# A change to a kernel

A Trainium2 kernel in raw Bass. Each change is traced through the code before it is run; then its result is given, and at the end why.

## The inputs

From the reference program:

~~~python
kernel_name = 'mk_macaron_d1_jaxref_r8_c5fa5e'
_drawn_inputs = setup_inputs
def setup_inputs(seed: int=0):
    np.random.seed(seed)
    _w = jnp.asarray
    def _L0_attn_setup():
        import jax, jax.numpy as jnp
        import numpy as np
        import math
        T = 0.28
        EPS = 1e-06
        D_MODEL = 128
        N_HEADS = 16
        D_K = D_MODEL // N_HEADS
        def compute_radius(t, epsilon):
            raw = math.sqrt(4.0 * t * math.log(1.0 / epsilon))
            return max(int(math.ceil(raw * 2.0)), 1)
        RADIUS = compute_radius(T, EPS)
        WIN = RADIUS + 1
        key = jax.random.key(seed)
        ks = jax.random.split(key, 5)
        B, S = (2, 512)
        x = jax.random.normal(ks[0], (B, S, D_MODEL), dtype=jnp.float32)
        scale = 1.0 / math.sqrt(D_MODEL)
        Wq = jax.random.normal(ks[1], (D_MODEL, D_MODEL), dtype=jnp.float32) * scale
        Wk = jax.random.normal(ks[2], (D_MODEL, D_MODEL), dtype=jnp.float32) * scale
        Wv = jax.random.normal(ks[3], (D_MODEL, D_MODEL), dtype=jnp.float32) * scale
        Wo = jax.random.normal(ks[4], (D_MODEL, D_MODEL), dtype=jnp.float32) * scale
        return {'x': x, 'Wq': Wq, 'Wk': Wk, 'Wv': Wv, 'Wo': Wo}
    _L0_attn_in = _L0_attn_setup()
    def _L0_ffn_setup():
        import jax, jax.numpy as jnp
        import numpy as np
        D = 128
        H = 512
        E = 8
        K = 2
        B, S = (4, 256)
        key = jax.random.key(seed)
        ks = jax.random.split(key, 8)
        def lin(k, fan_in, shape):
            bound = 1.0 / np.sqrt(fan_in)
            return jax.random.uniform(k, shape, jnp.float32, -bound, bound)
        return {'x': jax.random.normal(ks[0], (B, S, D), jnp.float32), 'Wg': lin(ks[1], D, (D, E)), 'bg': lin(ks[2], D, (E,)), 'W1': lin(ks[3], D, (E, D, H)), 'b1': lin(ks[4], D, (E, H)), 'W2': lin(ks[5], H, (E, H, D)), 'b2': lin(ks[6], H, (E, D))}
    _L0_ffn_in = _L0_ffn_setup()
    _d = {'L0_attn_x': _L0_attn_in['x'], 'L0_attn_Wq': _L0_attn_in['Wq'], 'L0_attn_Wk': _L0_attn_in['Wk'], 'L0_attn_Wv': _L0_attn_in['Wv'], 'L0_attn_Wo': _L0_attn_in['Wo'], 'L0_ffn_Wg': _L0_ffn_in['Wg'], 'L0_ffn_bg': _L0_ffn_in['bg'], 'L0_ffn_W1': _L0_ffn_in['W1'], 'L0_ffn_b1': _L0_ffn_in['b1'], 'L0_ffn_W2': _L0_ffn_in['W2'], 'L0_ffn_b2': _L0_ffn_in['b2']}
    _x0 = _d['L0_attn_x']
    _d['L0_attn_x'] = jax.random.normal(jax.random.fold_in(jax.random.key(seed), 1), (32, 256, 128), dtype=_x0.dtype)
    del _x0
    return _d
def setup_inputs(seed=0):
    import zlib
    import numpy as np
    out = dict(_drawn_inputs(seed))
    spreads = {}
    factors = {'L0_ffn_bg': 4.247, 'L0_ffn_b1': 8.0, 'L0_ffn_b2': 6.171}
    for name, (base, spread) in spreads.items():
        noise = np.random.default_rng([zlib.crc32(name.encode()), seed]).standard_normal(out[name].shape)
        drawn = base * np.exp(spread * noise) if base else spread * noise
        out[name] = jnp.asarray(drawn.astype(out[name].dtype))
    for name, factor in factors.items():
        out[name] = (out[name] * factor).astype(out[name].dtype)
    return out
~~~

## The kernel

This version passes the check below. Parts that the changes do not touch are left out, as marked.

~~~python
from contextlib import ExitStack
import concourse.bass as bass
from concourse import mybir
F32 = mybir.dt.float32
F16 = mybir.dt.float16
BF16 = mybir.dt.bfloat16
I32 = mybir.dt.int32
U32 = mybir.dt.uint32
ALU = mybir.AluOpType
ACT = mybir.ActivationFunctionType
X = mybir.AxisListType.X
P = 128
D = 128
E = 8
H = 512
HC = H // P
HEADS = 16
DK = D // HEADS
RADIUS = 8
W = RADIUS + 1
HALO = 4
SCORE_SCALE = 1.0 / (2.0 * 0.28)
LN_EPS = 1e-5
WS = 64.0
LOW = -1e30
J = 16
C = 4
JC = J // C
CH = 8
JH = J // CH
KV = J + RADIUS
SLOT_TILE = 256
SPARE = 10
TAIL = P
ROW = 288
Q = 4
JQ = J // Q
IDS = 8
Y_LAG = 2
H_RING = 6
DMA = 16
SPLITS = (((0,), (1,), (2,), (3,)), ((0, 1), (2,), (3,)))
LOADS = 4
SUMMED_BY_DVE = (1, 3, 5, 7)
BURST = 4
B2_LO = 32
ROOT_START = 1597463007.0
EARLY_END = (1, 0)
LATE_BEGIN = (4, 24)
AHEAD = (1, 1, 1)
PE_ORDER = (
    "rrrrrrrrrrrrrrrrrrerrrrrrrrreeeeeeeeeeeeeeeeeeeeeeeeeeeeeeeeeeeeeerreeeeeeeerrrrrrreeeeeeeeeeeeeeeeeeeeeeeeeee"
    "reeeeeeeeeeeeeeeeeeeeeeeeeeeeeeeeeeeeeeeeeeeeeeeeeeeeeeeepepeeeepepeeeepeeepepeeepeeeepeepeepeepeeepepepaaaaaa"
    "pepepaapepeeeeeeeeeeeeeeeaaaeeeeeeeeeeeeeeeeeeeaeeeeeeeeeeeeeeeeeeeeeeaeaaeepepaapappeepepeaapaaeaaapepaaeaape"
    "aaapepaapaapepaapeaapreaaaaerprpeereeeeeereereereaeereereaeeeeeaeereeaeeeeeeeeeeeeeeeeeaeeeeeaeeeeaappapapepep"
    "epepaaaapapapappaapaapaaapaapaapppaaaaaaraaeeeereeeeeeeerereeeereeereeeeaaeeaeereeareeeeereeaeeereaaaaaaaaaaaa"
    "aapaappaaapppaappaapppppppppaaaepapraaaeeaeeeeepeeereeeeeeereeeeeeerererererereeeeeeereeaaaeeaeeeeeeeeeeeeeeea"
    "eeeeeeeeaeeeaeaaaeeeeeeaaeaaeaaaeeeaaeaaeaaaeeeeeaaeaaeeeeeeeeerererrerereererereeeeeereeeeeeeeeeeeeeeeeeeeeee"
    "eeeeeeeeeeeeeeeeeeeeeeeeeeeeeeeeeeeeeeeeeeeeeeeeeeeeeeeeeeeeeeeeeeeeeeeeeeeeeeeeeeeeeeeeeeeeeeeeeeeeeeeeeeeeee"
    "eeeeeeeeeeeeeeeeeeeeeeeeeeeeeeeeeeeeeeeeeeeeeeeeeeeeeeeeeeeeeeeeeeeeeeeeeeeee"
)
DVE_ORDER = (
    "rrrrrrrhrrrhrrhhrrrrrrrrrrrhhrrrrrrrhhrhrhrrrhhrrrrrrrererreeeehhhheerrrrherererrrerrereeeeerrrrerererrerhhhee"
    "eeeppehheeppeppepeeeeeehheeeeeeaaaaahaeaaahhheaeaeaaeaaeaaeaeaeppeaaheaeaeppeppeapeaaaahaaeaaaaaeaaaaahaaeaaaa"
    "haaarrareaaaahhaaaeaaeaeaeaeaeaeaearaeraraepperrehhaeaappeppepaahhaaeaaaaaaahhaaaaaaaaaaaaaaarraaraaeahhaaeaea"
    "aeaaeaeaaeaeaeaaeaeaearererereaaaarahhappaaaaappapphphaaaaaarahaaahraarrraarrrraraaahahaaeaaeaaeaeaaeaaearerre"
    "rrrhhrareraerraeraaeehheaaaaeaaeaaaeaaaaaaaeaaahhaaaeaarrereheererrerrrrerherherrhreeeeeeeeeeeehheeeehheeeeeep"
    "peeppeeeeeeeeeeeeeeepepeepepeepepeepepeeeeeeeeeeepppp"
)
ACT_ORDER = (
    "rrrrrrrrrhhrrrrrrrrrrrrrrrherrrrhrrrrrrrrhrheeeeeerreeereerreereereeerheeheerreeeeerrrheeeeeereeeeeeeeeeeeheee"
    "eeeeeeeeheeeeeeeeeeeeeppeeeppppeepppeepppeeppheeppepepepeepeppephppephppaeeeeeeeeheeeeeeeeeeeeheeeeeeaeeeeeaap"
    "peeppppppppppeeppaapppeaeappppaappepprrrrehhrrrrrprparpeeereerereerreeeeeereeeeeeeeeeeeaaaeeeehppppppppppppppe"
    "eaappphppppaapppaapppprrrhrrhrrrreeeraeeerereereereeereereeaeeaaraahppaapppppphppppppaapppppppppppeprrrhrrhrrr"
    "eereepaeerpeeeeereeererrrereeeereeeeeeeeeeeaheeaeeeaeeeeaaeeaaeeeheeaaeeerrrhrrrrrreereerrrrerereereheeeeeeeee"
    "eeeeeeeeeeeeeeeheeeeeeeeeeeheeeeeeeeeeeeeeeeeeeeeeeeeeeeeeeeeeeeeeeeeeeeeeeeeeeeeeeeeeeeeeeeeeeeeeeeeeee"
)
POOL_ORDER = (
    "sssssyysyysyyyyyyyyyyyyyysyyyyyysyyyyyyyyyysyyyyyyyyysysysyyyyysyyyyyyyyyysyyysyyyyyyyyyyyyyssssssssyyyyyyyyyy"
    "yyyyyyyyyyssssssssyyyyyyyysyysyyyysyyyssssyyyyyysyyyyyysyyyyyyyyyyysssyyyyyyyyyyyysyyyyyysssyyyyyyyyyyyyyyyyyy"
    "yyyyyyyyyyyy"
)
SP_ORDER = (
    "tttttttttttttttttttttttttttttyyttttyytttttttttttttttttttttttyytttyyttttttttttttttttttyyttttyytttttttttttttttyy"
    "yytttttttttttttttttttttttttttttttttttttttttttttttttttttyytttyytttyttttttttttttyytttyytttyyytttyytttytttttyyyyy"
    "yyy"
)
def take_turns(order, **streams):
    for name in order:
        next(streams[name], None)
    for stream in streams.values():
        for _ in stream:
            pass
class Steps:
    def __init__(self, eng, sem):
        self.eng, self.sem, self.n = eng, sem, 0
    def did(self, ins):
        ins.then_inc(self.sem, 1)
        self.n += 1
    def settle(self):
        if self.n:
            self.eng.wait_ge(self.sem, self.n)
class Tile:
    def __init__(self, p, at, n_wide, first_of_part, first_in_map):
        self.p, self.at = p, at
        self.halves = 2 if at < n_wide[p] else 1
        self.slots, self.per = self.halves * P, HC // self.halves
        self.in_map = first_in_map[p] + at
        self.n = first_of_part[p] + at
        self.u = 0
        self.ring, self.par = self.n % 4, self.n % 2
        self.begins_late = self.n > 0 and at == 0
        self.stage = 0 if (p, at) < EARLY_END else 2 if (p, at) >= LATE_BEGIN else 1
        self.ahead = AHEAD[self.stage]
class Banks:
    def __init__(self, *rings):
        self.rings, self.uses, self.turns, self.last = rings, [], [0] * len(rings), {}
    def use(self, stage):
        ring = self.rings[stage]
        bank = ring[self.turns[stage] % len(ring)]
        self.turns[stage] += 1
        n = len(self.uses)
        self.uses.append((bank, self.last.get(bank, 0)))
        self.last[bank] = n + 1
def macaron(nc, x, Wq, Wk, Wv, Wo, Wg, bg, W1, b1, W2, b2, out):
    B, S, _ = x.shape
    N = B * S
    G = N // (P * J)
    PARTS = [gs for parts in SPLITS for gs in parts]
    PASS = [f for f, parts in enumerate(SPLITS) for _ in parts]
    NP = len(PARTS)
    GROUP = P * J
    TILES = G * J
    UNITS = [(2 * GROUP * len(gs) - E) // P + E for gs in PARTS]
    WIDE = [(n - E) // 2 for n in UNITS]
    HT = [n - w for n, w in zip(UNITS, WIDE)]
    FIRST = [sum(HT[:p]) for p in range(NP)]
    IN_MAP = [sum(-(-n // LOADS) * LOADS for n in HT[:p]) for p in range(NP)]
    MAP = IN_MAP[-1] + -(-HT[-1] // LOADS) * LOADS
    NT = sum(HT)
    HT_MAX = max(HT)
    REGION = [GROUP * len(gs) + TAIL for gs in PARTS]
    SLOTS = [E * n + SPARE * P for n in REGION]
    PART_OF = [[p for p in range(NP) if PASS[p] == f and g in PARTS[p]][0] for f in range(2) for g in range(G)]
    LOW_SEQ = S // J
    ALL_TILES = [Tile(p, at, WIDE, FIRST, IN_MAP) for p in range(NP) for at in range(HT[p])]
# ... lines 147 to 149 left out
    def y_moves(place, n):
        return DMA * sum(t.halves for t in ALL_TILES[:n] if t.n % IDS == place)
    x_sorted = [nc.dram_tensor(f"x_sorted{p}", [SLOTS[p], ROW // 2], F32, kind="Internal").ap() for p in range(NP)]
    y_pairs = nc.dram_tensor("y_pairs", [2 * N, D], F32, kind="Internal").ap()
# ... lines 154 to 156 left out
    with ExitStack() as ctx:
        def sb(name, shape, dt):
            return ctx.enter_context(nc.sbuf_tensor(name, shape, dt))
        def sem(name):
            return ctx.enter_context(nc.semaphore(name))
        def sems(name, n):
            return [sem(f"{name}{i}") for i in range(n)]
        x_sb = sb("x_sb", [P, TILES * D], F32)
        BLOCKS = E * HC
# ... lines 166 to 216 left out
        earlier = sb("earlier", [P, (E + 1) * E], F32)
        starts = sb("starts", [1, 2, E + 1], F32)
        steps = sb("steps", [1, 2, E + 1], F32)
        region = sb("region", [P, NP, E + 1], F32)
        row_off = sb("row_off", [1, 2 * (E + 1) + 1], F32)
        row_ids = sb("row_ids", [P, TILES * 2], I32)
# ... lines 223 to 225 left out
        tile_row = sb("tile_row", [1, MAP], I32)
        row_ends = sb("row_ends", [1, NP * E], I32)
        no_rows = sb("no_rows", [P, 1, ROW // 2], F32)
        xn_at = ([xn_r[:]] + [prod[:, i].rearrange("p j w d -> p (j w) d")[:, 0:J] for i in range(2)]
                 + [xn_r[:]] * (G + 1))
        XN_LAST = 3
# ... lines 232 to 239 left out
            def __init__(self, p):
                e1, n = E + 1, HT[p]
                flat, rest = xnT_r[0:1].rearrange("o k j n -> o (k j n)"), onehot[0:1].rearrange("o j k e -> o (j k e)")
                self.sums = flat[:, 0:2 * e1 * E].rearrange("o (k e f) -> o k e f", k=2, e=e1)
                self.begun = flat[:, 0:e1 * n].rearrange("o (e n) -> o e n", n=n)
                self.unit, self.expert, self.expert2, self.row, self.row2 = (rest[:, k * n:(k + 1) * n] for k in range(5))
        bank = [ctx.enter_context(nc.psum_tensor(f"bank{i}", [P, 512], F32)) for i in range(8)]
# ... lines 247 to 252 left out
        PREPS = len(prep_bank)
        def y_bank(t):
            return bank[y_banks.uses[t.n][0]][:, 0:t.halves * D].rearrange("p (i d) -> p i d", i=t.halves)
        def slots_of(t):
            return xsT[:, t.ring, 0:2 * t.slots].rearrange("p (s n) -> p s n", s=2)
        def h_part(t, b):
            return h_f[:, (t.u + b) % H_RING].rearrange("p (c n) -> p c n", n=t.slots)
        turn_bank = bank[5][:, 0:2 * P]
        def logit_bank(q):
            return bank[6][:, 0:J * E] if q < G else bank[5][:, 2 * P:2 * P + J * E]
        def rank_bank(q):
            return bank[6][:, J * E:(2 * J + 1) * E] if q < G else bank[5][:, 0:(J + 1) * E]
# ... lines 265 to 283 left out
        quads_ready = sem("quads_ready")
        gate_diff = sem("gate_diff")
        gate_exped = sem("gate_exped")
        gates_ready = sem("gates_ready")
        chosen_ready = sem("chosen_ready")
        rank_ready = sem("rank_ready")
        hi_ready = sem("hi_ready")
        hl_ready = sem("hl_ready")
        slots_ready = sem("slots_ready")
        rows_scattered = sems("rows_scattered", 2)
        plan_ready = sem("plan_ready")
        ends_ready = sem("ends_ready")
        tails_cleared = sems("tails_cleared", NP)
        y_loaded = sems("y_loaded", C)
        y_last_loaded = sems("y_last_loaded", len(PARTS[-1]) * C)
# ... lines 299 to 322 left out
        route_step = sem("route_step")
        prep_step = sem("prep_step")
        attend_step = sem("attend_step")
        N_CONSTS = 9
        POOL_STEPS = 21 + NP
        SCATTERS = J * DMA
        def sums_before(g, c):
            return g * (CH - len(SUMMED_BY_DVE)) + sum(k not in SUMMED_BY_DVE for k in range(c))
        def xt(t, n=1):
            return x_sb[:, t * D:(t + n) * D]
        def carry_waits(eng):
            eng.sem_inc(waits_carried)
        PAIRS = J // 2
        QUADS = J // 4
        class Norm:
            def __init__(self, kind):
                self.stats = sb(f"stats_{kind}", [P, PAIRS, 6], F32)
                self.var = sb(f"var_{kind}", [P, J], F32)
                self.bits = sb(f"bits_{kind}", [P, J], I32)
                self.square = sb(f"square_{kind}", [P, J], F32)
                self.rstd = sb(f"rstd_{kind}", [P, J], F32)
                self.shift = sb(f"shift_{kind}", [P, J], F32)
                self.ready = sem(f"norm_ready_{kind}")
                self.xn_ready = sem(f"xn_ready_{kind}")
        norm_r, norm_p = Norm("r"), Norm("p")
        def experts_of(engine, t):
            n = min(LOADS, HT[t.p] - t.at)
            return nc.values_load_multi_w_load_instructions(
                tile_expert[0:1, t.in_map:t.in_map + n], engines=[engine], min_val=0, max_val=E - 1,
                skip_runtime_bounds_check_because="the plan sums at most E - 1 marks of 0 or 1 to each")[1]
        block = ctx.enter_context(nc.Block())
        @block.sync
        def _(sp):
            sp.dma_start(xt(0, J // 2), x_v[0][:, 0:J // 2 * D]).then_inc(x_begun, DMA)
            sp.dma_start(xt(J // 2, J // 2), x_v[0][:, J // 2 * D:]).then_inc(x_loaded, DMA)
            for dst, src in ((wg_sb[:], Wg), (bg_bc[:], bg.rearrange("(o e) -> o e", o=1).to_broadcast([P, E])),
                             (b1_rows, b1.rearrange("e (c p) -> (e c) p", p=P)),
                             (qk_stage[:, 0:D], Wq), (qk_stage[:, D:], Wk), (wqkv[:, 2 * D:], Wv), (wo_sb[:], Wo),
                             (b2_stage[0:1, :], b2.rearrange("(o e) d -> o (e d)", o=1)),
                             (b2_stage[B2_LO:B2_LO + 1, :], b2.rearrange("(o e) d -> o (e d)", o=1))):
                sp.dma_start(dst, src).then_inc(consts_loaded, DMA)
            for g in range(1, G):
                sp.wait_ge(x_loaded, g * DMA)
                sp.dma_start(x_sb[:, g * J * D:(g + 1) * J * D], x_v[g]).then_inc(x_loaded, DMA)
                if g == 1:
                    sp.dma_start(w_stage.rearrange("p (e c) d -> p e (c d)", e=E),
                                 W1.rearrange("e d h -> d e h")).then_inc(w_loaded, DMA)
                    sp.dma_start(w2_sb[:].rearrange("p (e c) d -> p e c d", e=E),
                                 W2.rearrange("e (c p) d -> p e c d", p=P)).then_inc(w2_loaded, DMA)
            def clear_tails(p):
                sp.wait_ge(ends_ready, p + 1)
                for e in range(E):
                    at = p * E + e
                    row = sp.value_load(row_ends[0:1, at:at + 1], min_val=0, max_val=SLOTS[p] - TAIL)
                    sp.dma_start(x_sorted[p][bass.ds(row, TAIL), :].rearrange("(p i) c -> p i c", p=P),
                                 no_rows[:].to_broadcast([P, TAIL // P, ROW // 2])).then_inc(tails_cleared[p], DMA)
            def rows_sorted(p):
                sp.wait_ge(tails_cleared[p], (1 + E) * DMA)
                sp.wait_ge(plan_ready, p + 1)
                for r in range(2):
                    sp.wait_ge(rows_scattered[r], (PASS[p] * G + PARTS[p][-1] + 1) * SCATTERS)
            def load_x(t):
                row = sp.value_load(tile_row[0:1, t.in_map:t.in_map + 1], min_val=0, max_val=SLOTS[t.p] - t.slots)
                if t.n >= 4:
                    sp.wait_ge(h_done, ALL_TILES[t.n - 3].u)
                sp.dma_start_transpose(out=slots_of(t), in_=x_sorted[t.p].bitcast(F16)[bass.ds(row, t.slots), 0:2 * D]
                                       ).then_inc(xsT_loaded[t.ring], DMA)
                if t.n >= IDS:
                    sp.wait_ge(y_scattered[t.n % IDS], y_moves(t.n % IDS, t.n - IDS + 1))
                sp.dma_start(tile_ids[:, t.n % IDS, 0:t.halves],
                             x_sorted[t.p][bass.ds(row, t.slots), D:D + 2].rearrange("(i p) c -> p i c", i=t.halves)
                             ).then_inc(ids_loaded[t.n % IDS], DMA)
            def clear_spare(p):
                sp.dma_start(x_sorted[p][E * REGION[p]:, :].rearrange("(p n) c -> p n c", p=P),
                             no_rows[:].to_broadcast([P, SPARE, ROW // 2])).then_inc(tails_cleared[p], DMA)
            sp.wait_ge(pool_step, POOL_STEPS)
            clear_spare(0)
            def tiles():
                for t in ALL_TILES:
                    if t.at == 0:
                        clear_tails(t.p)
                        rows_sorted(t.p)
                    load_x(t)
                    if t.at == LOADS and t.p + 1 < NP:
                        clear_spare(t.p + 1)
                    yield
            def load_y(f, g):
                p = PART_OF[f * G + g]
                if g == PARTS[p][0]:
                    for s in range(IDS):
                        sp.wait_ge(y_scattered[s], y_moves(s, FIRST[p] + HT[p]))
                for c in range(C):
                    use = (f * G + g) * C + c
                    if use >= 2:
                        sp.wait_ge(combined, use - 1)
                    sp.dma_start(y_in[:, c % 2 * JC:(c % 2 + 1) * JC].rearrange("p j k d -> p (j k d)"),
                                 y_v[g][:, c * (2 * JC * D):(c + 1) * (2 * JC * D)]).then_inc(y_loaded[c], DMA)
                    yield
            def load_last(g):
                at = PARTS[-1].index(g)
                if at == 0:
                    for s in range(IDS):
                        sp.wait_ge(y_scattered[s], y_moves(s, NT))
                    sp.wait_ge(attn_added, G * CH)
                for c in range(C):
                    sp.dma_start(y_last[:, at, c * JC:(c + 1) * JC].rearrange("p j k d -> p (j k d)"),
                                 y_v[g][:, c * (2 * JC * D):(c + 1) * (2 * JC * D)]).then_inc(y_last_loaded[at * C + c], DMA)
                    yield
            def results():
                for g in range(G):
                    yield from load_y(0, g)
                for p in range(len(SPLITS[0]), NP - 1):
                    for g in PARTS[p]:
                        yield from load_y(1, g)
                        sp.wait_ge(combined, (G + g + 1) * C)
                        sp.dma_start(out_v[g], xt(g * J, J)).then_inc(out_stored, DMA)
                        yield
                for g in PARTS[-1]:
                    yield from load_last(g)
                for g in PARTS[-1]:
                    for c in range(C):
                        sp.wait_ge(combined, (G + g) * C + c + 1)
                        sp.dma_start(out_v[g][:, c * JC * D:(c + 1) * JC * D], xt(g * J + c * JC, JC)).then_inc(out_stored, DMA)
                        yield
            take_turns(SP_ORDER, t=tiles(), y=results())
            sp.wait_ge(out_stored, (G + len(PARTS[-1]) * (C - 1)) * DMA)
        @block.gpsimd
        def _(pool):
            pool.memset(no_rows[:], 0.0).then_inc(pool_step, 1)
            pool.memset(hl[:], 0.0).then_inc(pool_step, 1)
            pool.memset(ident[:], 0.0).then_inc(pool_step, 1)
            pool.memset(before16[:], 1.0).then_inc(pool_step, 1)
            pool.memset(window_mask[:], 0.0).then_inc(pool_step, 1)
            pool.memset(earlier[:], 1.0).then_inc(pool_step, 1)
            pool.memset(b2_hl[:], 0.0).then_inc(pool_step, 1)
            pool.memset(ones_b2[:], 1.0 / WS).then_inc(pool_step, 1)
            pool.iota(row_ids[:].rearrange("p (g r) -> p g r", g=G), [[2 * GROUP, G], [1, 2 * J]], base=0,
                      channel_multiplier=2 * J).then_inc(pool_step, 1)
            pool.wait_ge(pool_step, 9)
            pool.memset(no_rows[:].bitcast(I32)[:, :, D:D + 1], 2 * N).then_inc(pool_step, 1)
            pool.affine_select(out=ident[:], in_=ident[:], compare_op=ALU.not_equal, fill=1.0, base=0,
                               pattern=[[-1, P]], channel_multiplier=1).then_inc(pool_step, 1)
            pool.affine_select(out=before16[:], in_=before16[:], compare_op=ALU.is_gt, fill=0.0, base=0,
                               pattern=[[1, P]], channel_multiplier=-1).then_inc(pool_step, 1)
            pool.affine_select(out=window_mask[:].rearrange("p (j w) -> p j w", w=W),
                               in_=window_mask[:].rearrange("p (j w) -> p j w", w=W), compare_op=ALU.is_ge,
                               fill=LOW, base=-RADIUS, pattern=[[1, RADIUS], [1, W]],
                               channel_multiplier=0).then_inc(pool_step, 1)
            pool.affine_select(out=earlier[:].rearrange("o (e f) -> o e f", f=E),
                               in_=earlier[:].rearrange("o (e f) -> o e f", f=E), compare_op=ALU.is_gt,
                               fill=0.0, base=0, pattern=[[1, E + 1], [-1, E]],
                               channel_multiplier=0).then_inc(pool_step, 1)
            pool.iota(e_iota[:].rearrange("p (j e) -> p j e", e=E), [[0, J], [1, E]], base=0,
                      channel_multiplier=0, allow_small_or_imprecise_dtypes=True).then_inc(pool_step, 1)
            pool.iota(part_i[:], [[0, 1]], base=0, channel_multiplier=1).then_inc(pool_step, 1)
            for p in range(NP):
                pool.iota(region[:, p, :], [[REGION[p], E + 1]], base=0, channel_multiplier=0,
                          allow_small_or_imprecise_dtypes=True).then_inc(pool_step, 1)
            pool.iota(tile_no[:], [[1, HT_MAX]], base=0, channel_multiplier=0,
                      allow_small_or_imprecise_dtypes=True).then_inc(pool_step, 1)
# ... lines 483 to 487 left out
            def scatter_rows(f, g):
                q, p = f * G + g, PART_OF[f * G + g]
                pool.wait_ge(slots_ready, q + 1)
                for c in range(Q):
                    pool.wait_ge(hl_ready, Q * q + c + 1)
# ... lines 493 to 507 left out
            def scatter_y():
                for t in ALL_TILES:
                    pool.wait_ge(ids_loaded[t.n % IDS], (t.n // IDS + 1) * DMA)
                    pool.wait_ge(y_ready, t.n + 1)
                    carry_waits(pool)
                    for i in range(t.halves):
                        pool.indirect_dma_start(
                            out=y_pairs, out_offset=bass.IndirectOffsetOnAxis(ap=tile_ids[:, t.n % IDS, i, 0:1].bitcast(U32), axis=0),
                            in_=y_sb[:, t.n % IDS, i, :], in_offset=None, bounds_check=2 * N - 1, oob_is_err=False
                        ).then_inc(y_scattered[t.n % IDS], DMA)
                    yield
            def scatters():
                for g in range(G):
                    yield from scatter_rows(0, g)
                for g in range(G):
                    yield from scatter_rows(1, g)
            take_turns(POOL_ORDER, s=scatters(), y=scatter_y())
        @block.scalar
        def _(act):
            def normalise(norm, dst, t, n):
                for j in range(2):
                    ins = act.activation(dst[:, j, :], xt(t + j), ACT.Identity,
                                         bias=norm.shift[:, n + j:n + j + 1], scale=norm.rstd[:, n + j:n + j + 1])
                ins.then_inc(norm.xn_ready, 1)
# ... lines 532 to 548 left out
            def normalise_rows(q):
                act.wait_ge(norm_r.ready, q + 1)
                if q >= XN_LAST:
                    before = q - 1 if q > XN_LAST else 0
                    act.wait_ge(hl_ready, Q * (before + 1))
                    if before >= G:
                        act.wait_ge(xn_r_turned, PAIRS * (before - G + 1))
                    else:
                        act.wait_ge(quads_turned, QUADS * (before + 1))
                for i in range(PAIRS):
                    normalise(norm_r, xn_at[q][:, 2 * i:2 * i + 2, :], q % G * J + 2 * i, 2 * i)
                    yield
# ... lines 561 to 574 left out
            def highs():
                for q in range(2 * G):
                    for c in range(Q):
                        act.wait_ge(norm_r.xn_ready, q * PAIRS + (c + 1) * (PAIRS // Q))
                        if q or c >= 2:
                            act.wait_ge(rows_scattered[c % 2], q * SCATTERS + c // 2 * (2 * JQ * DMA))
                        act.copy(hl16[:, c % 2, :, :, 0:D], xn_at[q][:, c * JQ:(c + 1) * JQ, :].rearrange("p j (o d) -> p j o d", o=1)
                                 .to_broadcast([P, JQ, 2, D])).then_inc(hi_ready, 1)
                        yield
            def gate_exponentials(q):
                act.wait_ge(gate_diff, q + 1)
                act.activation(gate_exp[:], gate_exp[:], ACT.Exp).then_inc(gate_exped, 1)
                yield
            def copy_qkv(g):
                for k in range(KV):
                    act.wait_ge(qkv_done, g * KV + (k + 1))
                    if g:
                        act.wait_ge(pv_ready, (g - 1) * CH + min(k // 2, CH - 1) + 1)
                    lo = D if k < RADIUS else 0
                    act.copy(qkv[:, k, lo:3 * D], prep_bank[k % PREPS][:, lo:3 * D]).then_inc(qkv_ready, 1)
                    if (k + 1) % PREPS == 0:
                        yield
            def exponentials(g, h):
                mine = score[:, h * J // 2:(h + 1) * J // 2]
                act.wait_ge(score_ready, g * 2 + (h + 1))
                act.activation(mine, mine, ACT.Exp, scale=SCORE_SCALE).then_inc(prob_ready, 1)
                yield
            def copy_oT(g, c):
                act.wait_ge(o_turned, g * CH + (c + 1))
                act.copy(oT[:, c % 2], score_bank[c % 2][:, JH * D:2 * JH * D].rearrange("p (j n) -> p j n", n=P)
                         ).then_inc(oT_ready, 1)
                yield
            def attends():
                for g in range(G):
                    yield from exponentials(g, 0)
                    yield from exponentials(g, 1)
                    for c in range(CH):
                        yield from copy_oT(g, c)
            def round_weights():
                act.wait_ge(w_loaded, DMA)
                act.activation(w1_hl[:, :, 0, :], w_stage, ACT.Copy, scale=WS).then_inc(w_rounded, 1)
# ... lines 616 to 640 left out
            def prepares():
                for g in range(G):
                    yield from prepare(g)
                    yield from copy_qkv(g)
            def experts():
                for t in ALL_TILES:
# ... lines 647 to 652 left out
                    for b in range(t.halves):
                        u = t.u + b
                        act.wait_ge(h_done, u + 1)
                        if u >= H_RING:
                            act.wait_ge(y_done, tile_of_unit[u - H_RING] + 1)
                        for k in range(t.per):
                            ins = act.activation(h_part(t, b)[:, k, :], bank[h_banks.uses[u][0]][:, k * t.slots:(k + 1) * t.slots],
                                                 ACT.Gelu, bias=b1_cols[:, bass.ds(e * HC + (b * t.per + k), 1)], scale=1.0 / WS)
                        ins.then_inc(h_gelu, 1)
                        yield
            take_turns(ACT_ORDER, r=routes(), h=highs(), e=experts(), a=attends(), p=prepares())
        @block.tensor
        def _(pe):
            def prepare(g):
                for i in range(PAIRS):
                    n = g * PAIRS + i
                    pe.wait_ge(norm_p.xn_ready, n + 1)
                    if n >= PREPS:
                        pe.wait_ge(xnT_p_ready, n - PREPS + 1)
                    if g and i == 0:
                        pe.wait_ge(qkv_ready, g * KV)
                    for j in range(2):
                        ins = pe.transpose(prep_bank[i % PREPS][:, j * P:(j + 1) * P], xn_p[:, i % 2 * 2 + j, :], ident[:])
                    ins.then_inc(xn_p_turned, 1)
                    yield
            def turn_quad(q, i):
                n = q * QUADS + i
                pe.wait_ge(norm_r.xn_ready, 2 * n + 2)
                if n >= 2:
                    pe.wait_ge(quads_ready, n - 1)
                for j in range(4):
                    ins = pe.transpose(bank[4 + i % 2][:, j * P:(j + 1) * P], xn_at[q][:, 4 * i + j, :], ident[:])
                ins.then_inc(quads_turned, 1)
                yield
            def quad_logits(q, i):
                if q and i == 0:
                    pe.wait_ge(slots_ready, q)
                pe.wait_ge(quads_ready, q * QUADS + i + 1)
                for j in range(4 * i, 4 * i + 4):
                    ins = pe.matmul(logit_bank(q)[:, j * E:(j + 1) * E], xnT_p[:, j, HALO:HALO + P], wg_sb[:], start=True, stop=True)
                if i == QUADS - 1:
                    ins.then_inc(logits_made, 1)
                yield
            def make_logits(q):
                pe.wait_ge(slots_ready, q)
                if q % G == PARTS[PART_OF[q]][0]:
                    pe.wait_ge(plan_ready, PART_OF[q])
                for i in range(PAIRS + 1):
                    n = (q - G) * PAIRS + i
                    if i:
                        pe.wait_ge(xnT_r_ready, n)
                        for j in range(2):
                            at = (2 * i - 2 + j) * E
                            ins = pe.matmul(logit_bank(q)[:, at:at + E], xnT_r[:, (i - 1) % 2, j, :], wg_sb[:], start=True, stop=True)
                    if i == PAIRS:
                        ins.then_inc(logits_made, 1)
                    else:
                        pe.wait_ge(norm_r.xn_ready, q * PAIRS + i + 1)
                        for j in range(2):
                            ins = pe.transpose(turn_bank[:, j * P:(j + 1) * P], xn_at[q][:, 2 * i + j, :], ident[:])
                        ins.then_inc(xn_r_turned, 1)
                    yield
            def rank(q):
                pe.wait_ge(chosen_ready, q + 1)
                pe.matmul(rank_bank(q), before16[:], chosen[:], start=True, stop=False)
                for j in range(J):
                    ins = pe.matmul(rank_bank(q)[:, (j + 1) * E:(J + 1) * E].rearrange("p (n e) -> p n e", e=E), ones16[:],
                                    chosen[:, j * E:(j + 1) * E].rearrange("p (o e) -> p o e", o=1)
                                    .to_broadcast([P, J - j, E]), start=False, stop=(j == J - 1))
                ins.then_inc(rank_ready, 1)
                yield
            def make_qkv(g):
# ... lines 725 to 739 left out
                def add_channels(c):
                    pe.wait_ge(keys_multiplied, g * C + (c + 1))
                    if c >= 2:
                        pe.wait_ge(scores_taken, g * C + (c - 1))
                    products = prod[:, c % 2].rearrange("p j w (d h) -> p (j w) d h", h=HEADS)
                    for d in range(DK):
                        ins = pe.matmul(score_bank[c % 2][:, 0:JH * W * HEADS].rearrange("p (n h) -> p n h", h=HEADS), ident[:], products[:, :, d, :],
                                        start=(d == 0), stop=(d == DK - 1))
                        if d == DK - 1:
                            ins.then_inc(channels_added, 1)
                        if d % 4 == 3:
                            yield
                def add_window(c):
                    pe.wait_ge(pv_ready, g * CH + (c + 1))
                    if c >= 2:
                        pe.wait_ge(attn_added, g * CH + (c - 1))
                    for w in range(W):
                        ins = pe.matmul(score_bank[c % 2][:, 0:JH * D].rearrange("p (j d) -> p j d", d=D), ident[:],
                                        prod[:, c % 2, :, w, :], start=(w == 0), stop=(w == W - 1))
                        if w == W - 1:
                            ins.then_inc(pv_summed, 1)
                        if w % 3 == 2:
                            yield
                def turn_o(c):
                    pe.wait_ge(o_ready, g * CH + (c + 1))
                    if c in SUMMED_BY_DVE and c >= 2:
                        pe.wait_ge(attn_added, g * CH + (c - 1))
                    for j in range(JH):
                        ins = pe.transpose(score_bank[c % 2][:, (JH + j) * P:(JH + j + 1) * P], o_sb[:, c % 2, j, :], ident[:])
                    ins.then_inc(o_turned, 1)
                    yield
                def project(c):
                    pe.wait_ge(oT_ready, g * CH + (c + 1))
                    for j in range(JH):
                        ins = pe.matmul(score_bank[c % 2][:, j * D:(j + 1) * D], oT[:, c % 2, j, :], wo_sb[:],
                                        start=True, stop=True)
                    ins.then_inc(attn_done, 1)
                    yield
# ... lines 778 to 787 left out
            def attends():
                for g in range(G):
                    yield from attention(g)
# ... lines 791 to 815 left out
            def prepares():
                for g in range(G):
                    yield from prepare(g)
                    yield from make_qkv(g)
            w1_flat = w1_hl[:].rearrange("p n s d -> p (n s d)")
            w2_flat = w2_sb[:].rearrange("p n d -> p (n d)")
            def experts():
# ... lines 823 to 872 left out
                while behind:
                    yield from down(*behind.pop(0))
            take_turns(PE_ORDER, r=routes(), e=experts(), a=attends(), p=prepares())
        @block.vector
        def _(dve):
            st, pt, at = Steps(dve, route_step), Steps(dve, prep_step), Steps(dve, attend_step)
            def statistics(norm, steps, n, t0, first_loads=False):
                def did(ins):
                    steps.did(ins)
                    steps.settle()
# ... lines 883 to 905 left out
            def per_e(ap):
                return ap.rearrange("p (j e) -> p j e", e=E)
            def bc_e(ap):
                return ap.rearrange("p (j o) -> p j o", o=1).to_broadcast([P, J, E])
            def lows():
                def subtract_high(q, c):
                    dve.wait_ge(hi_ready, Q * q + c + 1)
                    dve.tensor_tensor(hl16[:, c % 2, :, :, D:2 * D],
                                      xn_at[q][:, c * JQ:(c + 1) * JQ, :].rearrange("p j (o d) -> p j o d", o=1)
                                      .to_broadcast([P, JQ, 2, D]), hl16[:, c % 2, :, :, 0:D], ALU.subtract)
                    at_id = q % G * (J * 2) + c * (2 * JQ)
                    dve.tensor_copy(hl[:, c % 2].bitcast(I32)[:, :, :, D:D + 1], row_ids[:, at_id:at_id + 2 * JQ]
                                    .rearrange("p (j k o) -> p j k o", k=2, o=1))
                    yield
                def add_gates(q, c):
                    dve.wait_ge(gates_ready, 2 * (q + 1))
                    at_id = q % G * (J * 2) + c * (2 * JQ)
                    dve.tensor_copy(hl[:, c % 2, :, :, D + 1:D + 2], gates[:, at_id:at_id + 2 * JQ]
                                    .rearrange("p (j k o) -> p j k o", k=2, o=1)).then_inc(hl_ready, 1)
                    yield
# ... lines 926 to 934 left out
            def route(f, g):
# ... lines 936 to 958 left out
                dve.tensor_tensor(per_e(chosen[:, 0:J * E]), onehot[:, :, 0, :], onehot[:, :, 1, :],
                                  ALU.add).then_inc(chosen_ready, 1)
                st.did(dve.tensor_tensor(gate_exp[:, :, 0:E], per_e(logits[:]), bc_e(top[:, 0, :]), ALU.subtract))
                st.settle()
# ... lines 963 to 974 left out
                st.settle()
                dve.tensor_copy(slots_all[:, g * (J * 2):(g + 1) * (J * 2)], slot_f[:]).then_inc(slots_ready, 1)
                yield
                dve.wait_ge(gate_exped, q + 1)
# ... lines 979 to 987 left out
            def combine(f, g, chunks=range(C)):
                for c in chunks:
# ... lines 990 to 992 left out
                    else:
                        dve.wait_ge(y_loaded[c], (f * G + g + 1) * DMA)
                    results = y_last[:, PARTS[-1].index(g), c * JC:(c + 1) * JC] if last else y_in[:, c % 2 * JC:(c % 2 + 1) * JC]
                    here = xt(g * J + c * JC, JC).rearrange("p (j d) -> p j d", d=D)
                    pt.did(dve.tensor_tensor(here, results[:, :, 0, :], here, ALU.add))
                    pt.settle()
                    dve.tensor_tensor(here, results[:, :, 1, :], here, ALU.add).then_inc(combined, 1)
                    yield
            def windows(lo, at, heads=False):
                a = qkv[:, lo:lo + 1, at:at + D]
                inner = [[DK, HEADS], [1, DK]] if heads else [[1, D]]
                return bass.AP(a.tensor, a.offset, [list(a.ap[0]), [3 * D, JH], [3 * D, W]] + inner)
            def attention(g):
                HJ = J // 2
# ... lines 1007 to 1022 left out
                def add_channels(c):
                    parts = prod[:, prod_of[c]].rearrange("p j w c -> p (j w) c")
                    for n in (D // 2, D // 4):
                        at.settle()
                        at.did(dve.tensor_tensor(parts[:, :, 0:n], parts[:, :, 0:n], parts[:, :, n:2 * n], ALU.add))
                    at.settle()
                    at.did(dve.tensor_tensor(score[:, c * JH:(c + 1) * JH].rearrange("p j w h -> p (j w) h"),
                                             parts[:, :, 0:HEADS], parts[:, :, HEADS:2 * HEADS], ALU.add))
                    yield
                def take_scores(c):
                    n = JH * W
                    dve.wait_ge(channels_added, g * C + (c + 1))
                    dve.tensor_tensor(score[:, c * JH:(c + 1) * JH].rearrange("p j w h -> p (j w) h"),
                                      score_bank[c % 2][:, 0:n * HEADS].rearrange("p (n h) -> p n h", h=HEADS),
                                      window_mask[:, c * n:(c + 1) * n].rearrange("p (n o) -> p n o", o=1)
                                      .to_broadcast([P, n, HEADS]), ALU.add).then_inc(scores_taken, 1)
                    yield
                def subtract_max(h):
                    mine = score[:, h * HJ:(h + 1) * HJ]
                    if h == 0:
                        dve.wait_ge(scores_taken, (g + 1) * C)
                    at.settle()
                    at.did(dve.tensor_reduce(smax[:], mine.rearrange("p j w h -> p j h w"), X, ALU.max))
                    at.settle()
                    dve.tensor_tensor(mine, mine, smax[:].rearrange("p j (o h) -> p j o h", o=1)
                                      .to_broadcast([P, HJ, W, HEADS]), ALU.subtract).then_inc(score_ready, 1)
                    yield
# ... lines 1050 to 1072 left out
                def add_probs(h):
                    n = HJ * HEADS
                    dve.wait_ge(prob_ready, g * 2 + (h + 1))
                    at.did(dve.tensor_reduce(ssum[:, h * n:(h + 1) * n].rearrange("p (j h) -> p j h", h=HEADS),
                                             score[:, h * HJ:(h + 1) * HJ].rearrange("p j w h -> p j h w"), X, ALU.add))
                    at.settle()
                    at.did(dve.reciprocal(sinv[:, h * n:(h + 1) * n], ssum[:, h * n:(h + 1) * n]))
                    yield
# ... lines 1081 to 1097 left out
                def add_attention(c):
                    dve.wait_ge(attn_done, g * CH + (c + 1))
                    here = xt(g * J + c * JH, JH)
                    dve.tensor_tensor(here, score_bank[c % 2][:, 0:JH * D], here, ALU.add).then_inc(attn_added, 1)
                    yield
                if g == 0:
                    dve.wait_ge(hl_ready, Q * 3)
                    dve.wait_ge(slots_ready, 3)
                yield from multiply_keys(0)
                yield from multiply_keys(1)
# ... lines 1108 to 1141 left out
            def attends():
                for g in range(G):
                    yield from attention(g)
            def split_weights():
                dve.wait_ge(w_rounded, 1)
                dve.scalar_tensor_tensor(out=w1_hl[:, :, 1, :], in0=w_stage, scalar=WS, in1=w1_hl[:, :, 0, :],
                                         op0=ALU.mult, op1=ALU.subtract).then_inc(w_split, 1)
                yield
            def copy_first_quads():
                for i in range(QUADS):
                    dve.wait_ge(quads_turned, i + 1)
                    dve.tensor_copy(xnT_p[:, 4 * i:4 * i + 4, HALO:HALO + P], bank[4 + i % 2][:].rearrange("p (j n) -> p j n", n=P)
                                    ).then_inc(quads_ready, 1)
                    yield
            def planned(ins):
                st.did(ins)
                st.settle()
# ... lines 1159 to 1209 left out
                def normed(q):
                    if q == 0:
                        dve.wait_ge(x_begun, DMA)
                    elif q < G:
                        dve.wait_ge(x_loaded, (q + 1) * DMA)
                    else:
                        dve.wait_ge(attn_added, (q - G + 1) * CH)
                    yield from statistics(norm_r, st, q, q % G * J, first_loads=q == 0)
# ... lines 1218 to 1247 left out
            def prepares():
                for g in range(G):
                    yield from combine(0, g)
                    dve.wait_ge(combined, (g + 1) * C)
                    yield from statistics(norm_p, pt, g, g * J)
                for g in range(G):
                    yield from combine(1, g)
            def experts():
                def take_y(t):
                    dve.wait_ge(y_done, t.n + 1)
                    if t.n >= IDS:
                        dve.wait_ge(y_scattered[t.n % IDS], y_moves(t.n % IDS, t.n))
                    dve.wait_ge(ids_loaded[t.n % IDS], (t.n // IDS + 1) * DMA)
                    dve.tensor_tensor(y_sb[:, t.n % IDS, 0:t.halves], y_bank(t), tile_ids[:, t.n % IDS, 0:t.halves, 1:2]
                                      .to_broadcast([P, t.halves, D]), ALU.mult).then_inc(y_ready, 1)
                for t in ALL_TILES:
                    take_y(t)
                    yield
            take_turns(DVE_ORDER, r=routes(), h=lows(), e=experts(), a=attends(), p=prepares())
_INS = ["L0_attn_x", "L0_attn_Wq", "L0_attn_Wk", "L0_attn_Wv", "L0_attn_Wo", "L0_ffn_Wg", "L0_ffn_bg",
        "L0_ffn_W1", "L0_ffn_b1", "L0_ffn_W2", "L0_ffn_b2"]
def kernel(**inputs):
# ... lines 1270 to 1275 left out
    for name in _INS:
        a = _np.ascontiguousarray(inputs[name])
        arrays[f"in_{name}"] = a
        args.append(nc.dram_tensor(f"in_{name}", a.shape, _mybir.dt.from_np(a.dtype), kind="ExternalInput").ap())
    args.append(nc.dram_tensor("out_0", arrays["in_L0_attn_x"].shape, F32, kind="ExternalOutput").ap())
    macaron(nc, *args)
    r = _run(nc, [arrays], core_ids=[0])
    return r.results[0]["out_0"]
~~~

## The check

Each version is built for the chip and then run in the instruction-level simulator with its race detector on. The run must end, and the outputs must be finite and agree with the reference within bounds. A version can fail by a data race, a semaphore race, a deadlock, NaN or inf, wrong values, a read of memory that it has not written, or a refusal by the build. The simulator fills memory that was never written with NaN and refuses most reads of bytes that still belong to an earlier tile. The race detector takes semaphore waits and drains, with what follows from them, as order. Queue order serves between TensorE's matmuls and transposes, except in the row-tile case below; on another engine it does not order a compute instruction's write after an earlier compute instruction's read, whatever the distance. It also counts as data races, when nothing orders them, two engines on one PSUM bank and 32-partition quadrant, reads included; two matmuls from different row tiles of one tiling mode into one bank and quadrant; and two Pool instructions in which different Q7 cores both read or both write the same 16 partitions, the cores being counted from each operand's start partition. A wait on an engine's compute instruction covers its earlier compute instructions. Most reads of SBUF or PSUM bytes last written under another tensor's name are refused, padding included.

## Change 1, to the kernel above

~~~diff
--- before.py
+++ after.py
@@ -376,6 +376,8 @@
                     row = sp.value_load(row_ends[0:1, at:at + 1], min_val=0, max_val=SLOTS[p] - TAIL)
                     sp.dma_start(x_sorted[p][bass.ds(row, TAIL), :].rearrange("(p i) c -> p i c", p=P),
                                  no_rows[:].to_broadcast([P, TAIL // P, ROW // 2])).then_inc(tails_cleared[p], DMA)
+                    if e % 4 == 3:
+                        yield
             def rows_sorted(p):
                 sp.wait_ge(tails_cleared[p], (1 + E) * DMA)
                 sp.wait_ge(plan_ready, p + 1)
@@ -400,12 +402,14 @@
             def tiles():
                 for t in ALL_TILES:
                     if t.at == 0:
-                        clear_tails(t.p)
                         rows_sorted(t.p)
                     load_x(t)
                     if t.at == LOADS and t.p + 1 < NP:
                         clear_spare(t.p + 1)
                     yield
+            def tails():
+                for p in range(NP):
+                    yield from clear_tails(p)
             def load_y(f, g):
                 p = PART_OF[f * G + g]
                 if g == PARTS[p][0]:
@@ -444,7 +448,7 @@
                         sp.wait_ge(combined, (G + g) * C + c + 1)
                         sp.dma_start(out_v[g][:, c * JC * D:(c + 1) * JC * D], xt(g * J + c * JC, JC)).then_inc(out_stored, DMA)
                         yield
-            take_turns(SP_ORDER, t=tiles(), y=results())
+            take_turns(SP_ORDER, t=tiles(), c=tails(), y=results())
             sp.wait_ge(out_stored, (G + len(PARTS[-1]) * (C - 1)) * DMA)
         @block.gpsimd
         def _(pool):
@@ -686,7 +690,7 @@
                 yield
             def quad_logits(q, i):
                 if q and i == 0:
-                    pe.wait_ge(slots_ready, q)
+                    pe.wait_ge(chosen_ready, q)
                 pe.wait_ge(quads_ready, q * QUADS + i + 1)
                 for j in range(4 * i, 4 * i + 4):
                     ins = pe.matmul(logit_bank(q)[:, j * E:(j + 1) * E], xnT_p[:, j, HALO:HALO + P], wg_sb[:], start=True, stop=True)
~~~

### Trace

1. The hunks, in order.
 - `clear_tails(p)` becomes a generator that yields after e = 3 and e = 7. It touches `x_sorted[p]`, `row_ends` and `tails_cleared[p]`.
 - `tiles()` loses its call `clear_tails(t.p)` before `rows_sorted(t.p)`. A new generator `tails()` runs `clear_tails(0..NP-1)`.
 - The SP call becomes `take_turns(SP_ORDER, t=tiles(), c=tails(), y=results())`.
 - In `quad_logits`, the PE wait `slots_ready >= q` becomes `chosen_ready >= q`. It guards bank 6, which holds `logit_bank(q)` and `rank_bank(q)` for q < G.

2. Generator conversion. SPLITS has four parts in the first pass and three in the second, so NP = 7. Per part, eight DMAs each add 16 to `tails_cleared[p]`. The addresses, the `ends_ready >= p + 1` wait and the count are unchanged. The source `no_rows` is written by Pool, and SP waits `pool_step >= POOL_STEPS` before any stream starts. Calling the function now only makes an object, but the one caller uses `yield from`, so the body does run whenever `tails()` is advanced.

3. Removed call. What did `rows_sorted(0)` depend on? Its first wait is `sp.wait_ge(tails_cleared[p], (1 + E) * DMA)`, which is 9 * 16 = 144. `clear_spare(0)`, issued before the streams, supplies 16. The eight tail DMAs supply the other 128. The removed call had put those eight ahead of the wait in SP's own instruction stream. They must now come from stream `c`.

4. When is stream `c` advanced? `take_turns` does `for name in order: next(streams[name], None)`, then drains what remains in dictionary order. SP_ORDER is not in the diff. Its three literals hold only the letters `t` and `y`; there is no `c`. So `tails()` is never advanced in the first loop. In the second loop, `t` is drained first, then `c`, then `y`.

5. First trip by hand. The first letter is `t`. `tiles()` begins with the tile where p = 0 and at = 0, calls `rows_sorted(0)`, and emits the wait for 144 on SP. All following `t` and `y` instructions are emitted behind it, including the waits of parts 1 to 6. Only after every `t` tile has been emitted does `tails()` emit `clear_tails(0)`. No part's tail DMA comes earlier in the program.

6. Can something else raise `tails_cleared[0]` to 144? The printed increments are the spare clear (16) and the tail clears (8 * 16), both on SP. The passing total is exactly 1 + 8 DMAs, which matches the threshold with nothing over. Part of `scatter_rows` is left out, but its scatters are counted on `rows_scattered`, as the last wait in `rows_sorted` shows. SP is one sequencer with one program counter, so the tail DMAs behind the wait cannot issue. The semaphore stays at 16 and SP never leaves this wait.

7. Consequences downstream. No `load_x` runs, so `ids_loaded[0]` stays 0. Pool stops in `scatter_y` at `pool.wait_ge(ids_loaded[t.n % IDS], ...)`, and DVE stops in `take_y` on the same semaphore. Nothing outside SP can release SP.

8. The PE wait. Is bank 6 still protected? Logits occupy columns 0:128 and rank 128:264 of the same bank, over all quadrants. `rank(q)` comes before `quad_logits(q + 1, 0)` on PE, because the old `slots_ready` wait depended on it. `chosen_ready` is raised before DVE consumes the rank result; `slots_ready` is raised after it. So the new wait alone does not cover DVE's rank read. The Trainium skill says that any two engines on one bank and quadrant must be kept apart, whatever the columns.

9. Does another wait restore that order? `quads_ready >= q * QUADS + i + 1` remains; for q = 1 it needs 5. The printed `copy_first_quads` raises it only four times, on DVE. The later copies are in `copy_turned`, which is left out, as are PE's `routes` and DVE's rank read. A PSUM conflict in the early routing is therefore plausible, but the printed lines do not settle it. It would occur before or around the SP stop in simulated time.

10. Weighing. The SP stall holds on every schedule and follows wholly from printed lines: the wait for 144 precedes the only source of 128 of it, on the same engine. The bank 6 race is a real second suspicion but rests on lines left out. The forecast is a hang at the first `rows_sorted(0)`, with a PSUM bank race as the main alternative.

Verdict before the run: it deadlocks (chance of passing: 2 in 100).

### Result

The version failed with a data race.

~~~text
PsumBankConflict: PSUM bank conflict (core 0): DVE READ(bank6) and the earlier PE WRITE(bank6) both use PSUM bank 6, partitions 0-31, and nothing orders them: the earlier instruction is PE instruction #124 and engine DVE is only synchronized with PE instructions through #115.
Prior Instruction I-14869 :  PE Matmult wait:S[quads_ready]>=11 out=[dt.float32@bank6_set+64:[[512, 128], [1, 8]]] in=[dt.float32@wg_sb_set:[[8, 128], [1, 8]], dt.float32@xnT_p_set+1060:[[2112, 128], [1, 128]]] start_tensor_calc=True stop_tensor_calc=True tile_size=(128, 128) tile_position=(0, 0) 
Current Instruction I-37186 : DVE TensorTensor wait:S[rank_ready]>=2 out=[dt.float32@xnT_r_set+256:[[512, 128], [1, 128]]] in=[dt.float32@bank6_set+128:[[512, 128], [1, 128]], dt.float32@region_set+9:[[63, 128], [0, 16], [1, 8]]] op=AluOpType.add  update:S[route_step]++1
~~~

## Why change 1 failed

Another version passed the same check. Against the failing version:

~~~diff
--- before.py
+++ after.py
@@ -49,41 +49,41 @@
 LATE_BEGIN = (4, 24)
 AHEAD = (1, 1, 1)
 PE_ORDER = (
-    "rrrrrrrrrrrrrrrrrrerrrrrrrrreeeeeeeeeeeeeeeeeeeeeeeeeeeeeeeeeeeeeerreeeeeeeerrrrrrreeeeeeeeeeeeeeeeeeeeeeeeeee"
-    "reeeeeeeeeeeeeeeeeeeeeeeeeeeeeeeeeeeeeeeeeeeeeeeeeeeeeeeepepeeeepepeeeepeeepepeeepeeeepeepeepeepeeepepepaaaaaa"
-    "pepepaapepeeeeeeeeeeeeeeeaaaeeeeeeeeeeeeeeeeeeeaeeeeeeeeeeeeeeeeeeeeeeaeaaeepepaapappeepepeaapaaeaaapepaaeaape"
-    "aaapepaapaapepaapeaapreaaaaerprpeereeeeeereereereaeereereaeeeeeaeereeaeeeeeeeeeeeeeeeeeaeeeeeaeeeeaappapapepep"
-    "epepaaaapapapappaapaapaaapaapaapppaaaaaaraaeeeereeeeeeeerereeeereeereeeeaaeeaeereeareeeeereeaeeereaaaaaaaaaaaa"
-    "aapaappaaapppaappaapppppppppaaaepapraaaeeaeeeeepeeereeeeeeereeeeeeerererererereeeeeeereeaaaeeaeeeeeeeeeeeeeeea"
-    "eeeeeeeeaeeeaeaaaeeeeeeaaeaaeaaaeeeaaeaaeaaaeeeeeaaeaaeeeeeeeeerererrerereererereeeeeereeeeeeeeeeeeeeeeeeeeeee"
+    "rrrrrrrrrrrrrrrrrrrrrrrrrreeeeeereeeeeeeeeeeeeeeereeeereeeeeeerreeeeereeeeeeeeeereereeeeeeeeeeeeeeeereeeeeeeee"
+    "ereeeeeeeeeeereeeeeeeeeeeeeeeeeeeeeeeeeeeeeeeeeeeeeeeeeeeeeeeeeepeepeeeeeeeeppeeeeeppepepepepeepepepeepepapaaa"
+    "aaaapeepepeeeepeeeeeeeeaaeeaeeeeeeeeeeeeeeeeaeeeeeeeeeeeeeeeeeaaeaeeepeepapaeepaeepapapepepeaeaapaaeeeeaeaaeae"
+    "aaaepapapaapepeeapeaaaaaaaeprpreereepereprarereeeeareaeereeeeeeeeereeeeeeeeeeaeeeeaeeeaeeeaeepepeepeaeaapeaepa"
+    "apeaaapapeaeaeaapepaaapeeaapapaepepapaaeaaaaarepeepepreeereeereaeprareeaeeereeeereeraeeeeaaereeaeeaaaeeaaaaaaa"
+    "aaaaaaappppppppapapapapppppaapaapaepaeaeareeepreereeeeeeereeereeereereeereraaeeereeaeeeeeeeeeeeeeeeeaeeaeeaeee"
+    "aeeeeeeeeeeaeaaeeeeeaeaeaaeeaeaeaeaeaaeeaeeaeaaeeaeaaeeaeeeeeeeeeeeeeeeereereereereereereereerereeeeeereeeeeee"
     "eeeeeeeeeeeeeeeeeeeeeeeeeeeeeeeeeeeeeeeeeeeeeeeeeeeeeeeeeeeeeeeeeeeeeeeeeeeeeeeeeeeeeeeeeeeeeeeeeeeeeeeeeeeeee"
     "eeeeeeeeeeeeeeeeeeeeeeeeeeeeeeeeeeeeeeeeeeeeeeeeeeeeeeeeeeeeeeeeeeeeeeeeeeeee"
 )
 DVE_ORDER = (
-    "rrrrrrrhrrrhrrhhrrrrrrrrrrrhhrrrrrrrhhrhrhrrrhhrrrrrrrererreeeehhhheerrrrherererrrerrereeeeerrrrerererrerhhhee"
-    "eeeppehheeppeppepeeeeeehheeeeeeaaaaahaeaaahhheaeaeaaeaaeaaeaeaeppeaaheaeaeppeppeapeaaaahaaeaaaaaeaaaaahaaeaaaa"
-    "haaarrareaaaahhaaaeaaeaeaeaeaeaeaearaeraraepperrehhaeaappeppepaahhaaeaaaaaaahhaaaaaaaaaaaaaaarraaraaeahhaaeaea"
-    "aeaaeaeaaeaeaeaaeaeaearererereaaaarahhappaaaaappapphphaaaaaarahaaahraarrraarrrraraaahahaaeaaeaaeaeaaeaaearerre"
-    "rrrhhrareraerraeraaeehheaaaaeaaeaaaeaaaaaaaeaaahhaaaeaarrereheererrerrrrerherherrhreeeeeeeeeeeehheeeehheeeeeep"
-    "peeppeeeeeeeeeeeeeeepepeepepeepepeepepeeeeeeeeeeepppp"
+    "rrrrrhrrhrrrrrhrrrrrhrrrhrrhrrrrrhhrrrhrrhhhrrrrhrrerrerrehrreehheererereherrrhereerreeheeeerrereereherreerpep"
+    "ererehpepehppeperrereeeehrheeeeahaeaahhaaahaaaeaeaeaaeaaaeaeaaepaepaehepaeppeapepaaehaaaaaaaeeahaaaaeaaaaaaeaa"
+    "aaaehrrraaaeaahahaaaeaeaaaaeaeaeaeaeaarreraeppreaaeprhpephpepaaeaaaeaaaaaaaaaeaahhaaaahhaaaeaaarrraaaahaehaaaa"
+    "eaaeaaaaeaaaeaeaeaaererreaaerraehaaeaeraaaahaaaappahhappapppaaaahahrraarararrrraaraaahaaaaeaeaeaaaeaaeharrrerr"
+    "ehahaeaeaerarrereaaeheaaaaaerhreaaaaraeaaaaaeahaeaaaeaharrereeeehehererrerrhereeeerhrereereeeeeehhphpeeepephep"
+    "eeeeeeeppeereerpeeeeeeepeeeeeeeeeeeepeeeepeeeeeeppppp"
 )
 ACT_ORDER = (
-    "rrrrrrrrrhhrrrrrrrrrrrrrrrherrrrhrrrrrrrrhrheeeeeerreeereerreereereeerheeheerreeeeerrrheeeeeereeeeeeeeeeeeheee"
-    "eeeeeeeeheeeeeeeeeeeeeppeeeppppeepppeepppeeppheeppepepepeepeppephppephppaeeeeeeeeheeeeeeeeeeeeheeeeeeaeeeeeaap"
-    "peeppppppppppeeppaapppeaeappppaappepprrrrehhrrrrrprparpeeereerereerreeeeeereeeeeeeeeeeeaaaeeeehppppppppppppppe"
-    "eaappphppppaapppaapppprrrhrrhrrrreeeraeeerereereereeereereeaeeaaraahppaapppppphppppppaapppppppppppeprrrhrrhrrr"
-    "eereepaeerpeeeeereeererrrereeeereeeeeeeeeeeaheeaeeeaeeeeaaeeaaeeeheeaaeeerrrhrrrrrreereerrrrerereereheeeeeeeee"
-    "eeeeeeeeeeeeeeeheeeeeeeeeeeheeeeeeeeeeeeeeeeeeeeeeeeeeeeeeeeeeeeeeeeeeeeeeeeeeeeeeeeeeeeeeeeeeeeeeeeeeee"
+    "rrrrrrrrhhrrrrrrrrrrrrrrhrerhrrrrrrrrrrhrrrheheeeeeeeerhrrrerreeeererrreeerreeereeeheeeheeeeeeeeeeeeeeeeeeeeee"
+    "reheeeeeeeeeeeeeeeeeeheeeepeppeeeehpppeepppepepppppeppeppepepeppehppepepaeeeepeeeheeeeeheeeeeeeeeeeaeaaeepeppp"
+    "ppeepppeppppapppaeppeeeeaaepapeappeprrrrerprhhrrprarperepreerreerrpeeeeeeereeeeeeeaaeeeapeppeppppeeppapeaehppp"
+    "papepaepphpaapppeprrerhperrhrrreprpepreearererrepeereereaaeeeareeaaahahppppppppppppppppapapppppppepprrrehrrerp"
+    "rrrereeerhaeereereererrepereeeeeeeeeeeaaeeaeeheeeeeeeeaaeeaeeaheeeaeeaeeeerreeerrrrrrreerhreerreeehrereereeere"
+    "eeeeeeeeeeeeeeeeeeeeeeehheeeeeeeeeeeeeeeeeeeeeeeeeeeeeeeeeeeeeeeeeeeeeeeeeeeeeeeeeeeeeeeeeeeeeeeeeeeeeee"
 )
 POOL_ORDER = (
-    "sssssyysyysyyyyyyyyyyyyyysyyyyyysyyyyyyyyyysyyyyyyyyysysysyyyyysyyyyyyyyyysyyysyyyyyyyyyyyyyssssssssyyyyyyyyyy"
-    "yyyyyyyyyyssssssssyyyyyyyysyysyyyysyyyssssyyyyyysyyyyyysyyyyyyyyyyysssyyyyyyyyyyyysyyyyyysssyyyyyyyyyyyyyyyyyy"
+    "ssssssyyysyyysyyyyyyyyyyyyysyyyyyysyyyyyysyyyyyysyyyyyyyysyyysyyyyyyyyyyyyyssyyyyyyyyyyyyysysysysssssyyyyyyyyy"
+    "yyyyyyysyyysssssssyyyyyysysyyyysyysyyysysyysysyyyyyyyyysysyyysyyyysyyyyyysyysysyyyyyyyyysyyyyyyyyyyyyyyyyyyyyy"
     "yyyyyyyyyyyy"
 )
 SP_ORDER = (
-    "tttttttttttttttttttttttttttttyyttttyytttttttttttttttttttttttyytttyyttttttttttttttttttyyttttyytttttttttttttttyy"
-    "yytttttttttttttttttttttttttttttttttttttttttttttttttttttyytttyytttyttttttttttttyytttyytttyyytttyytttytttttyyyyy"
-    "yyy"
+    "ccttttttcttctttttttttttttttttttctttyytytttyttttcttttttttttttcttttyytttytytttctttttttttttttttyytttyyttttttttttt"
+    "ttttttcyycyytttttttttttttttttctctttttttttttttttttttcttttttttyyttcytytytytttttttytttytttyttttttyttytttttytttttt"
+    "tyttytttyyyyyyyyy"
 )
 def take_turns(order, **streams):
     for name in order:
@@ -690,7 +690,7 @@
                 yield
             def quad_logits(q, i):
                 if q and i == 0:
-                    pe.wait_ge(chosen_ready, q)
+                    pe.wait_ge(slots_ready, q)
                 pe.wait_ge(quads_ready, q * QUADS + i + 1)
                 for j in range(4 * i, 4 * i + 4):
                     ins = pe.matmul(logit_bank(q)[:, j * E:(j + 1) * E], xnT_p[:, j, HALO:HALO + P], wg_sb[:], start=True, stop=True)
~~~

The message names a DVE read of `bank6_set+128` under `rank_ready>=2`, so the rank sums of q = 1, and a PE matmul into `bank6_set+64` under `quads_ready>=11`. From `q * QUADS + i + 1` that is q = 2, i = 2, and offset 64 is j = 8. Both `logit_bank(q)` and `rank_bank(q)` lie in `bank[6]` while q < G.

The change made `quad_logits(2, 0)` wait for `chosen_ready` 2. DVE raises that before PE even makes the rank, so it says nothing of the later rank read. The numbers fit rank(1) ending likely at PE #115: eight logit matmuls (i = 0, 1) follow, then #124. The wait on `quads_ready` did not supply the order either, as the message shows.

In the passing kernel `slots_ready >= q` protected this. It is raised by the copy from `slot_f`, after the settles on `route_step`, which the rank read updates. The repair's `pe.wait_ge(slots_ready, q)` restores that order and is a cure.

The rule is the checker's, and the Trainium skill's PSUM page agrees: a TensorE write and a VectorE read in one bank and quadrant collide, disjoint columns included. On a chip overlapping accesses raise `PSUM_COLLISION` and can return wrong data, so it is a real hazard.

The trace in hindsight. Step 10 went wrong in the ranking. Step 8 had found the fault: `chosen_ready` precedes DVE's rank read and `slots_ready` follows it. Step 9 then left it open and step 10 put the hang first, although step 9 itself placed the race "before or around the SP stop in simulated time".

What was not followed is which work SP's stop leaves free. The x loads are issued before `take_turns`, and the printed PE waits of the first-pass logits and ranks name no SP tile load, so bank 6 can be reached with SP stuck. A hang is reported only once everything stops; a race is reported when it is met.

Steps 3 to 6 hold: 9 * 16 = 144, only 16 from `clear_spare(0)`, and no `c` in that SP_ORDER. Step 7 names the wrong stop for DVE: `take_y` waits for `y_done` before `ids_loaded`, so with no tile loaded DVE would stop at `y_done` first. The hang stood behind the race and was not run. The passing version does not have it: its SP_ORDER starts with "cc", two turns that issue all eight tail clears of part 0 before the first `t`.

To carry over. When a wait that guards a shared PSUM bank is moved to an earlier semaphore, check that the new one is raised after the other engine's last read of that bank, other columns included. When a hang is also certain, ask which engines still run and could meet a race first.
